# A change to a kernel

A Trainium2 kernel in Tile for eight cores. Each change is traced through the code before it is run; then its result is given, and at the end why.

## The inputs

From the reference program:

~~~python
kernel_name = 'mk_seq_postln_d1_jaxref_r8_803af0'
_drawn_inputs = setup_float32
def setup_float32(seed: int=0):
    np.random.seed(seed)
    _w = jnp.asarray
    def _L0_attn_setup():
        import jax, jax.numpy as jnp
        import numpy as np
        NUM_HEADS = 16
        HIDDEN = 128
        HEAD_DIM = HIDDEN // NUM_HEADS
        def _rope_cos_sin(S, head_dim):
            inv = 1.0 / 10000.0 ** (jnp.arange(0, head_dim, 2, dtype=jnp.float32) / head_dim)
            t = jnp.arange(S, dtype=jnp.float32)
            ang = jnp.outer(t, inv)
            return (jnp.cos(ang), jnp.sin(ang))
        def _apply_rope(x, cos, sin):
            B, S, nh, hd = x.shape
            xr = x[..., 0::2]
            xi = x[..., 1::2]
            c = cos[None, :, None, :]
            s = sin[None, :, None, :]
            or_ = xr * c - xi * s
            oi_ = xr * s + xi * c
            return jnp.stack([or_, oi_], axis=-1).reshape(B, S, nh, hd)
        key = jax.random.key(0)
        k1, k2, k3, k4, k5 = jax.random.split(key, 5)
        std = 1.0 / np.sqrt(HIDDEN)
        return {'x': jax.random.normal(k1, (2, 256, HIDDEN), dtype=jnp.float32), 'wq': jax.random.normal(k2, (HIDDEN, HIDDEN), dtype=jnp.float32) * std, 'wk': jax.random.normal(k3, (HIDDEN, HIDDEN), dtype=jnp.float32) * std, 'wv': jax.random.normal(k4, (HIDDEN, HIDDEN), dtype=jnp.float32) * std, 'wo': jax.random.normal(k5, (HIDDEN, HIDDEN), dtype=jnp.float32) * std}
    _L0_attn_in = _L0_attn_setup()
    def _L0_ffn_setup():
        import jax, jax.numpy as jnp
        import numpy as np
        key = jax.random.key(0)
        kx, kw = jax.random.split(key)
        x = jax.random.normal(kx, (32, 512, 128), dtype=jnp.float32)
        weight = jax.random.normal(kw, (128, 128), dtype=jnp.float32) * 0.01
        return {'x': x, 'weight': weight}
    _L0_ffn_in = _L0_ffn_setup()
    _d = {'L0_attn_x': _L0_attn_in['x'], 'L0_attn_wq': _L0_attn_in['wq'], 'L0_attn_wk': _L0_attn_in['wk'], 'L0_attn_wv': _L0_attn_in['wv'], 'L0_attn_wo': _L0_attn_in['wo'], 'L0_ffn_weight': _L0_ffn_in['weight']}
    _x0 = _d['L0_attn_x']
    _d['L0_attn_x'] = jax.random.normal(jax.random.fold_in(jax.random.key(0), 1), (16, 512, 128), dtype=_x0.dtype)
    del _x0
    return _d
def setup_float32(seed=0):
    import zlib
    import numpy as np
    out = dict(_drawn_inputs(seed))
    spreads = {}
    factors = {}
    for name, (base, spread) in spreads.items():
        noise = np.random.default_rng([zlib.crc32(name.encode()), seed]).standard_normal(out[name].shape)
        drawn = base * np.exp(spread * noise) if base else spread * noise
        out[name] = jnp.asarray(drawn.astype(out[name].dtype))
    for name, factor in factors.items():
        out[name] = (out[name] * factor).astype(out[name].dtype)
    return out
def setup_inputs():
    return {k: jnp.asarray(v).astype(jnp.bfloat16) for k, v in setup_float32(0).items()}
~~~

## The kernel

This version passes the check below.

~~~python
from contextlib import ExitStack
import ml_dtypes
import numpy as np
import concourse.bass as bass
from concourse import mybir
F32 = mybir.dt.float32
BF16 = mybir.dt.bfloat16
I32 = mybir.dt.int32
ALU = mybir.AluOpType
ACTF = mybir.ActivationFunctionType
AX = mybir.AxisListType
ENG = mybir.EngineType
S = 512
H = 128
NH = 16
HD = 8
EPS = 1e-5
GRP = 3
EARLY = (2, 2, 2, 2)
SHORT = 38
BLOCKS = [(0, 0, 256), (0, 256, 256), (1, 0, 256), (1, 256, 128), (1, 384, 96), (1, 480, 32)]
LAST = len(BLOCKS) - 1
NP = 16
LIMIT = 70.0
def input_shard_spec():
    return {"L0_attn_x": (("core_a", "core_b", "hbm"), None, None)}
def _consts():
    o = np.arange(128)
    inv = 1.0 / 10000.0 ** (np.arange(0, HD, 2, dtype=np.float32) / HD)
    ang = np.outer(inv[(o % HD) // 2], np.arange(S, dtype=np.float32))
    cos = np.cos(ang)
    sin = np.sin(ang) * np.where(o % 2 == 0, -1.0, 1.0)[:, None]
    kmask = np.zeros((128, 4), np.float32)
    hsum = np.zeros((128, NH), np.float32)
    for r in range(128):
        kmask[r, (r % 32) // 8] = 1.0
        hsum[r, r // 8] = 1.0
    bf = lambda v: np.ascontiguousarray(np.concatenate(v, axis=1).astype(ml_dtypes.bfloat16))
    return bf([cos[:, :256], sin[:, :256], kmask, hsum]), bf([cos[:, 256:], sin[:, 256:]])
def kernel(tc, ins, outs):
    nc = tc.nc
    x, wq, wk, wv, wo, wf = (ins[k] for k in ("L0_attn_x", "L0_attn_wq", "L0_attn_wk", "L0_attn_wv", "L0_attn_wo", "L0_ffn_weight"))
    out = outs[0]
    c0, c1 = _consts()
    c0_d = nc.inline_tensor(c0, "cst_0")
    c1_d = nc.inline_tensor(c1, "cst_1")
    scale = float(1.0 / np.sqrt(HD))
    with ExitStack() as es:
        cst = es.enter_context(tc.sbuf_pool(name="cst", bufs=1))
        work = es.enter_context(tc.sbuf_pool(name="work", bufs=2))
        pp = es.enter_context(tc.sbuf_pool(name="pp", bufs=NP))
        es.enter_context(tc.manual_schedule(engines={ENG.PE, ENG.Activation, ENG.DVE, ENG.SP, ENG.Pool}))
        c0_t = cst.tile([128, c0.shape[1]], BF16, name="c0_t")
        c1_t = cst.tile([128, c1.shape[1]], BF16, name="c1_t")
        w_t = {n: cst.tile([128, 128], BF16, name=f"w_{n}") for n in ("q", "k", "v", "o", "f")}
        x_t = cst.tile([128, 2, 4, H], BF16, name="x_t")
        nc.sync.dma_start(out=x_t[:, 0], in_=x[0].rearrange("(p t) h -> p t h", t=4))
        nc.sync.dma_start(out=w_t["k"][:], in_=wk[:, :])
        nc.sync.dma_start(out=w_t["q"][:], in_=wq[:, :])
        nc.sync.dma_start(out=c0_t[:], in_=c0_d[:, :])
        nc.sync.dma_start(out=c1_t[:], in_=c1_d[:, :])
        nc.sync.dma_start(out=x_t[:, 1], in_=x[1].rearrange("(p t) h -> p t h", t=4))
        nc.sync.dma_start(out=w_t["v"][:], in_=wv[:, :])
        nc.sync.dma_start(out=w_t["o"][:], in_=wo[:, :])
        nc.sync.dma_start(out=w_t["f"][:], in_=wf[:, :])
        tabs = [[c0_t[:, 0:256], c0_t[:, 256:512]], [c1_t[:, 0:256], c1_t[:, 256:512]]]
        kmask = c0_t[:, 512:516]
        hsum = c0_t[:, 516:532]
        ident_t = cst.tile([128, 128], BF16, name="ident_t")
        swap_t = cst.tile([128, 128], BF16, name="swap_t")
        ones_t = cst.tile([128, 128], BF16, name="ones_t")
        nhalf = cst.tile([128, 2], F32, name="nhalf")
        eps2 = cst.tile([128, 1], F32, name="eps2")
        slow = cst.tile([128, 256], mybir.dt.int16, name="slow")
        vpad = cst.tile([128, 2, 4, NH, 32], BF16, name="vpad")
        zero = cst.tile([128, 256], BF16, name="zero")
        ident, swap = ident_t[:], swap_t[:]
        one_t = cst.tile([128, 1], BF16, name="one_t")
        nc.vector.memset(one_t[:], 1.0)
        nc.vector.memset(ones_t[:], 1.0)
        nc.gpsimd.affine_select(out=ident_t[:], in_=ones_t[:], compare_op=ALU.is_equal, fill=0.0, base=0, pattern=[[-1, 128]], channel_multiplier=1)
        nc.scalar.preload_act_table_set("natural_log_exp_and_others")
        iv = ident_t[:].rearrange("p (i two) -> p i two", two=2)
        sv = swap_t[:].rearrange("p (i two) -> p i two", two=2)
        nc.vector.tensor_copy(out=sv[:, :, 0], in_=iv[:, :, 1])
        nc.vector.tensor_copy(out=sv[:, :, 1], in_=iv[:, :, 0])
        nc.gpsimd.memset(nhalf[:], -0.5)
        nc.gpsimd.memset(eps2[:], EPS * EPS)
        every = [cst.tile([min(128, qn), qn * 1024 // min(128, qn)], BF16, name=f"every{i}") for i, (_, _, qn) in enumerate(BLOCKS)]
        cc = es.enter_context(tc.collective(replica_groups=[list(range(8))], shared_outs=[e[:] for e in every], sems=len(BLOCKS)))
        vp = vpad[:].rearrange("p b k (g i) c -> p (b k) g i c", i=2)
        def ready_vpad(b):
            nc.gpsimd.memset(vpad[:, b], 0.0)
            nc.gpsimd.memset(vp[:, 4 * b:4 * b + 4, :, 0, 16:17], 1.0)
            nc.gpsimd.memset(vp[:, 4 * b:4 * b + 4, :, 1, 24:25], 1.0)
        ready_vpad(0)
        wT = cst.tile([128, 5, 128], BF16, name="wT")
        wT0 = cst.tile([128, 2, 128], BF16, name="wT0")
        nc.vector.memset(wT0[:], 0.0)
        xT = cst.tile([128, 2, S], BF16, name="xT")
        q_t = cst.tile([128, 2, S], BF16, name="q_t")
        k_t = cst.tile([128, 2, S], BF16, name="k_t")
        kz = cst.tile([128, 4, 2, S], BF16, name="kz")
        sq = cst.tile([128, 2, 2, S], BF16, name="sq")
        def mask(b, sl, a):
            nc.vector.tensor_scalar(kz[:, a, b, sl], k_t[:, b, sl], kmask[:, a:a + 1], None, ALU.mult)
        h0, h1, full = slice(0, 256), slice(256, 512), slice(0, 512)
        pools = ExitStack()
        pstb = pools.enter_context(tc.psum_pool(name="pstb", bufs=1, side="right"))
        with ExitStack() as first:
            pst = first.enter_context(tc.psum_pool(name="pst", bufs=1))
            wp = [pst.tile([128, 2, 128], BF16, name=f"wp{i}") for i in range(2)]
            pj = {i: (pst if i == 2 else pstb).tile([128, 256], F32, name=f"pj{i}") for i in (2, 3, 0, 1)}
            xh0 = [pstb.tile([128, 2, 64], BF16, name=f"xh{i}") for i in range(2)]
            def busy(n, i=2):
                nc.tensor.matmul(pj[i][:, 0:n], lhsT=one_t[:].to_broadcast([128, 128]), rhs=one_t[:].to_broadcast([128, n]), start=True, stop=True, skip_group_check=True)
            for n in [256] * 9 + [128]:
                busy(n)
            def xT_dst(hf):
                return xT[:, 0, 256 * hf:256 * hf + 256].rearrange("h (p t) -> h t p", t=4)
            def w_pair(n, w):
                for m, idn in enumerate((ident, swap)):
                    nc.tensor.transpose(wp[n][:, m], w_t[w][:], idn)
            def proj(i, w):
                nc.tensor.matmul(pj[i][:], lhsT=w, rhs=xT[:, 0, h0], start=True, stop=True)
            for t in range(4):
                nc.tensor.transpose(xh0[t // 2][:, t % 2], x_t[0:64, 0, t], ident_t[0:64, 0:64])
            w_pair(0, "k")
            nc.vector.tensor_copy(out=xT_dst(0)[:, 0:2], in_=xh0[0][:])
            nc.scalar.copy(out=xT_dst(0)[:, 2:4], in_=xh0[1][:])
            nc.vector.tensor_copy(out=wT0[:].rearrange("h m (j c) -> h m j c", j=4)[:, :, :, 0:8], in_=wp[0][:].rearrange("h m (j c) -> h m j c", j=4)[:, :, :, 0:8])
            w_pair(1, "q")
            busy(240, 3)
            proj(1, wT0[:, 1])
            proj(0, wT0[:, 0])
            nc.vector.tensor_copy(out=wT[:, 2:4], in_=wp[1][:])
            proj(3, wT[:, 3])
            proj(2, wT[:, 2])
            nc.vector.tensor_copy(out=wT[:, 0:2], in_=wp[0][:])
            ev = work.tile([128, 3, 2, 256], BF16, name="ev")
            ta = work.tile([128, 3, 256], BF16, name="ta")
            tb = work.tile([128, 3, 256], BF16, name="tb")
            nc.scalar.copy(out=ev[:, 0, 0], in_=pj[0][:])
            nc.scalar.copy(out=ev[:, 1, 0], in_=pj[2][:])
            nc.vector.tensor_mul(tb[:, 0], pj[1][:], tabs[0][1])
            nc.vector.tensor_mul(tb[:, 1], pj[3][:], tabs[0][1])
            nc.vector.tensor_mul(ta[:, 0], ev[:, 0, 0], tabs[0][0])
            nc.vector.tensor_mul(ta[:, 1], ev[:, 1, 0], tabs[0][0])
            nc.vector.tensor_add(kz[:, 0, 0, h0], ta[:, 0], tb[:, 0])
            nc.vector.tensor_add(q_t[:, 0, h0], ta[:, 1], tb[:, 1])
            for t in range(4):
                nc.tensor.transpose(xh0[t // 2][:, t % 2], x_t[64:128, 0, t], ident_t[64:128, 64:128])
            nc.scalar.copy(out=xT_dst(1)[:, 0:2], in_=xh0[0][:])
            nc.scalar.copy(out=xT_dst(1)[:, 2:4], in_=xh0[1][:])
            proj(0, wT[:, 0])
            proj(1, wT[:, 1])
            nc.scalar.copy(out=ev[:, 2, 0], in_=pj[0][:])
            nc.scalar.copy(out=ev[:, 2, 1], in_=pj[1][:])
            nc.vector.tensor_mul(ta[:, 2], ev[:, 2, 0], tabs[0][0])
            nc.vector.tensor_mul(tb[:, 2], ev[:, 2, 1], tabs[0][1])
            nc.vector.tensor_add(k_t[:, 0, h0], ta[:, 2], tb[:, 2])
            mask(0, h0, 1)
        ready_vpad(1)
        nc.gpsimd.memset(zero[:], 0.0)
        nc.gpsimd.memset(slow[:], 0)
        ps0 = es.enter_context(tc.psum_pool(name="ps0", bufs=1))
        pools.close()
        ps1 = es.enter_context(tc.psum_pool(name="ps1", bufs=1))
        pacc = es.enter_context(tc.psum_pool(name="pacc", bufs=1))
        pm = es.enter_context(tc.psum_pool(name="pm", bufs=1))
        def rope_half(dst, n, b, hf, bank):
            sl = (h0, h1)[hf]
            pa = bank([128, 2, 256], F32)
            for m in range(2):
                nc.tensor.matmul(pa[:, m], lhsT=wT[:, n + m], rhs=xT[:, b, sl], start=True, stop=True, skip_group_check=True)
            t1 = work.tile([128, 2, 256], BF16, name="t1")
            for m in range(2):
                nc.vector.tensor_mul(t1[:, m], pa[:, m], tabs[hf][m])
            nc.vector.tensor_add(dst[:, b, sl], t1[:, 0], t1[:, 1])
        def square(eng, n, b):
            src = (q_t, k_t)[n]
            eng.tensor_tensor(out=sq[:, n, b], in0=src[:, b], in1=src[:, b], op=ALU.mult)
        def wv_t(bank):
            t = bank([128, 1024], BF16)
            nc.tensor.transpose(t[:, 0:128], w_t["v"][:], ident)
            nc.vector.tensor_copy(out=wT[:, 4], in_=t[:, 0:128])
        def x1_t(bank):
            t = bank([128, 1024], BF16)
            for i in range(4):
                nc.tensor.transpose(t[:, i * 128:(i + 1) * 128], x_t[:, 1, i], ident)
            nc.vector.tensor_copy(out=xT[:, 1].rearrange("h (p t) -> h t p", t=4), in_=t[:, 0:512].rearrange("h (t p) -> h t p", t=4))
        def vproj(b, bank):
            pv = bank([128, S], F32)
            for kt in range(4):
                nc.tensor.matmul(pv[:, kt * 128:(kt + 1) * 128], lhsT=xT[:, b, kt * 128:(kt + 1) * 128], rhs=wT[:, 4], start=True, stop=True, skip_group_check=True)
            for i in range(2):
                src = pv[:].rearrange("p (g i d) -> p g i d", i=2, d=8)[:, :, i]
                dst = vpad[:, b].rearrange("p k (g i) c -> p (k g) i c", i=2)[:, :, i, 8 * i:8 * i + 8]
                nc.vector.tensor_copy(out=dst, in_=src)
        r1 = cst.tile([128, 2, 128], BF16, name="r1")
        r2 = cst.tile([128, 2, 128], BF16, name="r2")
        mT = cst.tile([128, 128], BF16, name="mT")
        wop = cst.tile([128, 2, 4, 32], BF16, name="wop")
        mm = cst.tile([128, 128], BF16, name="mm")
        cen = cst.tile([128, 128], BF16, name="cen")
        def ffn_a():
            s1 = work.tile([128, 128], BF16, name="s1")
            s2 = work.tile([128, 128], BF16, name="s2")
            nc.gpsimd.tensor_single_scalar(s1[:], w_t["f"][:], 0.0, ALU.is_gt)
            nc.gpsimd.tensor_single_scalar(s2[:], w_t["f"][:], 0.0, ALU.is_lt)
            nc.gpsimd.tensor_tensor(out=s1[:], in0=s1[:], in1=s2[:], op=ALU.subtract)
            nc.gpsimd.memset(wop[:], 0.0)
            nc.gpsimd.tensor_copy(out=wop[:, :, :, 0:16], in_=w_t["o"][:].rearrange("h (j p c) -> h p j c", p=2, c=16))
            nc.gpsimd.tensor_tensor(out=mT[:], in0=s1[:], in1=ident, op=ALU.add)
        def ffn_b(bank):
            nc.gpsimd.tensor_scalar(cen[:], ident, -1.0 / 128.0, None, ALU.add)
            nc.gpsimd.tensor_scalar(r1[:, 1], ident, -1.0 / 128.0, float(np.sqrt(EPS)), ALU.add, ALU.mult)
            pt = bank([128, S], F32)
            nc.tensor.matmul(pt[:, 0:128], lhsT=mT[:], rhs=cen[:], start=True, stop=True)
            nc.vector.tensor_copy(out=mm[:], in_=pt[:, 0:128])
        def ffn_c(bank):
            pg = bank([128, S], F32)
            nc.tensor.matmul(pg[:, 0:128], lhsT=cen[:], rhs=mm[:], start=True, stop=True)
            nc.vector.tensor_copy(out=r1[:, 0], in_=pg[:, 0:128])
        def ffn_d(bank):
            ph = bank([128, S], F32)
            nc.tensor.matmul(ph[:, 0:256], lhsT=w_t["o"][:], rhs=r1[:].rearrange("p a c -> p (a c)"), start=True, stop=True)
            nc.vector.tensor_copy(out=r2[:].rearrange("p a c -> p (a c)"), in_=ph[:, 0:256])
        gst = {}
        def guard_a(bank):
            pn = bank([128, 2, 8, NH], F32)
            for n in range(2):
                for t in range(8):
                    nc.tensor.matmul(pn[:, n, t], lhsT=sq[:, n, t // 4, (t % 4) * 128:(t % 4 + 1) * 128], rhs=hsum, start=True, stop=True, skip_group_check=True)
            nm = work.tile([128, 2, NH], BF16, name="nm")
            nc.vector.tensor_reduce(out=nm[:], in_=pn[:].rearrange("p n t h -> p n h t"), axis=AX.X, op=ALU.max)
            gst["nm"] = nm
        def guard_b(bank):
            pt = bank([128, 2, 128], BF16)
            for n in range(2):
                nc.tensor.transpose(pt[0:NH, n], gst["nm"][:, n], ident)
            m2 = work.tile([128, 2], F32, name="m2")
            nc.vector.tensor_reduce(out=m2[0:NH], in_=pt[0:NH], axis=AX.X, op=ALU.max)
            m1 = work.tile([128, 1], F32, name="m1")
            big = work.tile([128, 1], BF16, name="big")
            nc.vector.tensor_tensor(out=m1[0:NH], in0=m2[0:NH, 0:1], in1=m2[0:NH, 1:2], op=ALU.mult)
            nc.vector.tensor_scalar(m1[0:NH], m1[0:NH], (LIMIT / scale) ** 2, None, ALU.is_le)
            nc.vector.tensor_scalar(big[0:NH], m1[0:NH], -1.0, 1.0, ALU.mult, ALU.add)
            gst["big"] = big
        flag = cst.tile([1, 1], I32, name="flag")
        def guard_c(bank):
            pf = bank([128, S], F32)
            nc.tensor.matmul(pf[0:1, 0:1], lhsT=gst["big"][0:NH], rhs=ones_t[0:NH, 0:1], start=True, stop=True)
            nc.vector.tensor_copy(out=flag[:], in_=pf[0:1, 0:1])
        def slow_softmax():
            onT_slow = cst.tile([128, 2, 2 * S], BF16, name="onT_slow")
            woT = cst.tile([128, 2, 128], BF16, name="sl_woT")
            qs = cst.tile([128, 128], BF16, name="sl_q")
            kr = cst.tile([128, S], BF16, name="sl_kr")
            km = cst.tile([128, 1], F32, name="sl_km")
            vs = cst.tile([128, 4, 4, 16], BF16, name="sl_v")
            pq = cst.tile([128, S], BF16, name="sl_p")
            pqT = cst.tile([128, 4, 128], BF16, name="sl_pT")
            mx = cst.tile([128, 1], F32, name="sl_m")
            sm = cst.tile([128, 1], F32, name="sl_s")
            o64 = cst.tile([128, 4, 16], BF16, name="sl_o64")
            on = cst.tile([128, 128], BF16, name="sl_on")
            nc.vector.memset(onT_slow[:], 0.0)
            osl = onT_slow[:].rearrange("p n s -> p (n s)")
            va = vpad[:].rearrange("p b k (j a) c -> p b k j a c", a=4)
            with tc.For_i(0, 4, 1) as a, tc.For_i(0, 8, 1) as bt:
                b = bt // 4
                nc.vector.tensor_copy(out=qs[:], in_=q_t[:].rearrange("p b s -> p (b s)")[:, bass.ds(bt * 128, 128)])
                nc.vector.tensor_copy(out=km[:], in_=kmask[:, bass.ds(a, 1)])
                nc.vector.tensor_copy(out=kr[:], in_=k_t[:].rearrange("p b s -> p (b s)")[:, bass.ds(b * 512, 512)])
                nc.vector.tensor_scalar(kr[:], kr[:], km[:], None, ALU.mult)
                nc.vector.tensor_copy(out=vs[:], in_=va[:, bass.ds(b, 1), :, :, bass.ds(a, 1), 0:16].rearrange("p n k j m c -> p (n k) (j m) c"))
                for j in range(4):
                    rows = slice(32 * j, 32 * j + 32)
                    sp = pm.tile([128, 512], F32, name="sl_sp", tag="M")
                    nc.tensor.matmul(sp[:], lhsT=qs[rows, :], rhs=kr[rows], start=True, stop=True)
                    nc.vector.tensor_reduce(out=mx[:], in_=sp[:], axis=AX.X, op=ALU.max)
                    nc.vector.tensor_scalar(mx[:], mx[:], -scale, None, ALU.mult)
                    nc.scalar.activation(pq[:], sp[:], ACTF.Exp, bias=mx[:], scale=scale, accum_out=sm[:])
                    pt = pm.tile([128, 4, 128], BF16, name="sl_pt", tag="M")
                    for kt in range(4):
                        nc.tensor.transpose(pt[:, kt], pq[:, kt * 128:(kt + 1) * 128], ident)
                    nc.vector.tensor_copy(out=pqT[:], in_=pt[:])
                    av = pm.tile([128, 16], F32, name="sl_av", tag="M")
                    for kt in range(4):
                        nc.tensor.matmul(av[:], lhsT=pqT[:, kt], rhs=vs[:, kt, j], start=kt == 0, stop=kt == 3)
                    nc.vector.reciprocal(sm[:], sm[:])
                    nc.vector.tensor_scalar(o64[:, j], av[:], sm[:], None, ALU.mult)
                nc.vector.memset(on[:], 0.0)
                nc.vector.tensor_copy(out=on[:].rearrange("p (j c) -> p j c", j=4)[:, :, 0:16], in_=o64[:])
                pt = pm.tile([128, 1024], BF16, name="sl_ot", tag="M")
                nc.tensor.transpose(pt[:, 0:128], on[:], ident)
                ot = osl[:, bass.ds((a // 2) * 1024 + bt * 128, 128)]
                nc.vector.tensor_tensor(out=ot, in0=ot, in1=pt[:, 0:128], op=ALU.add)
            for p in range(2):
                pt = pm.tile([128, 1024], BF16, name="sl_wo", tag="M")
                nc.tensor.transpose(pt[:, 0:128], wop[:, p].rearrange("h j c -> h (j c)"), ident)
                nc.vector.tensor_copy(out=woT[:, p], in_=pt[:, 0:128])
            with tc.For_i(0, 2, 1) as b:
                ph = pm.tile([128, 512], F32, name="sl_h", tag="M")
                for p in range(2):
                    nc.vector.tensor_copy(out=kr[:], in_=osl[:, bass.ds(p * 1024 + b * 512, 512)])
                    nc.tensor.matmul(ph[:], lhsT=woT[:, p], rhs=kr[:], start=p == 0, stop=p == 1)
                xb = xT[:].rearrange("p b s -> p (b s)")[:, bass.ds(b * 512, 512)]
                nc.vector.tensor_tensor(out=xb, in0=xb, in1=ph[:], op=ALU.add)
            nc.vector.memset(slow[:], -1)
            nc.vector.memset(q_t[:], 0.0)
            for b in range(2):
                for i in range(2):
                    nc.vector.memset(vpad[:, b].rearrange("p k (g i) c -> p (k g) i c", i=2)[:, :, i, 8 * i:8 * i + 8], 0.0)
        def guard():
            fv = nc.values_load(flag[0:1, 0:1], min_val=0, max_val=NH)
            with tc.If(fv > 0):
                slow_softmax()
        groups = []
        steps = {}
        def emit(grp, width):
            for c, pieces in enumerate(grp):
                col = 0
                for key, a, j, kt, qs, n in pieces:
                    steps.setdefault(key, []).append((len(groups), c, col, a, j, kt, qs - BLOCKS[key[0]][1], n))
                    col += n
            groups.append((grp, width))
        seq = []
        for blk, (b, q0, qn) in enumerate(BLOCKS[:-2]):
            nk = 512 // qn
            order = [(a, kp) for kp in range(4 // nk) for a in range(4)] if blk == 0 else [(a, kp) for a in range(4) for kp in range(4 // nk)]
            for a, kp in order:
                for j in range(4):
                    seq.append([((blk, a, kp), a, j, nk * kp + h, q0, qn) for h in range(nk)])
        A, B = LAST - 1, LAST
        (b, qa, na), (_, qb, nb) = BLOCKS[A], BLOCKS[B]
        FIRST = 12
        def bank_a(a, j):
            return [((A, a, 0), a, j, kt, qa, na) for kt in range(4)]
        def bank_b(j):
            return [((B, 0 if 4 * a + kt < FIRST else 1, 0), a, j, kt, qb, nb) for a in range(4) for kt in range(4)]
        for a in range(4):
            seq.insert(len(seq) - 16 + 4 * a + EARLY[a], bank_a(a, 3) + bank_b(3)[4 * a:4 * a + 4])
        while seq:
            n = 2 if len(groups) == SHORT else GRP
            emit(seq[:n], 512)
            seq = seq[n:]
        for a in range(4):
            emit([bank_a(a, j) for j in range(3)], 4 * na)
        emit([bank_b(j)[:FIRST] for j in range(3)], nb * FIRST)
        emit([bank_b(j)[FIRST:] for j in range(3)], nb * (16 - FIRST))
        G = len(groups)
        quads = sorted(steps)
        done_at = {key: max(t[0] for t in steps[key]) for key in quads}
        ptiles = {}
        acc = {}
        def scores(g):
            sp = (ps0, ps1)[g % 2].tile([128, GRP, 512], F32, name="sp", tag="S")
            p = pp.tile([128, GRP, 512], BF16, name="p", tag="P")
            ptiles[g] = p
            grp, width = groups[g]
            for h in range(16):
                for c, pieces in enumerate(grp):
                    if h >= len(pieces):
                        continue
                    key, a, j, kt, q0, n = pieces[h]
                    b = BLOCKS[key[0]][0]
                    col = sum(t[-1] for t in pieces[:h])
                    rows = slice(32 * j, 32 * j + 32)
                    nc.tensor.matmul(sp[:, c, col:col + n], lhsT=kz[rows, a, b, kt * 128:(kt + 1) * 128], rhs=q_t[rows, b, q0:q0 + n], start=True, stop=True, skip_group_check=True)
            n = len(grp)
            nc.scalar.activation(p[:, 0:n, 0:width], sp[:, 0:n, 0:width], ACTF.Exp, scale=scale)
        def av(key):
            blk = key[0]
            b, q0, qn = BLOCKS[blk]
            if blk not in acc:
                acc[blk] = (pm if blk == LAST else pacc).tile([128, 2 * qn], F32, name="acc", tag="M" if blk == LAST else "A")[:]
            for g, c, col, a, j, kt, q, n in sorted(steps[key], key=lambda t: (t[3], t[5], t[4])):
                dst = acc[blk].rearrange("p (a q) -> p a q", a=2)[32 * j:32 * j + 32, a // 2]
                pt = ptiles[g][:, c, col:col + n]
                vt = vpad[:, b, kt, 4 * j + a]
                flags = dict(start=a % 2 == 0 and kt == 0, stop=a % 2 == 1 and kt == 3, skip_group_check=True, tile_position=(0, 32 * j))
                if blk == LAST:
                    nc.tensor.matmul(dst, lhsT=pt, rhs=vt, **flags)
                else:
                    nc.tensor.matmul(dst[:, q:q + n], lhsT=vt, rhs=pt, **flags)
        class Norm:
            def __init__(self, blk, name, transposed=False):
                self.n = n = BLOCKS[blk][2] // 32
                self.acc = acc[blk].rearrange("p (a q) -> p a q", a=2)
                if transposed:
                    self.tt = self.acc.unsqueeze(2)
                else:
                    self.tt = work.tile([128, 2, n, 32], F32, name=f"tt{name}")[:]
                self.rec = work.tile([128, 2, n, 2], F32, name=f"rec{name}")
                self.pad = work.tile([128, n, 32], BF16, name=f"pad{name}")
                self.onT = work.tile([128, 32 * n], BF16, name=f"onT{name}")
            def t1(self, ps_):
                nc.vector.transpose(out=self.tt[:, ps_].rearrange("p a n c -> p (a n c)"), in_=self.acc[:, ps_].rearrange("p a q -> p (a q)"))
            def inv(self, ps_):
                nc.vector.reciprocal(self.rec[:, ps_], self.tt[:, ps_, :, 16:32:8])
            def mul(self, p):
                nc.vector.tensor_mul(
                    self.pad[:, :, 16 * p:16 * p + 16].rearrange("p n (i d) -> p n i d", i=2),
                    self.tt[:, p, :, 0:16].rearrange("p n (i d) -> p n i d", i=2),
                    self.rec[:, p].unsqueeze(3).to_broadcast([128, self.n, 2, 8]),
                )
            def t2(self):
                nc.vector.transpose(out=self.onT[:], in_=self.pad[:].rearrange("p n c -> p (n c)"))
        both = slice(0, 2)
        def send(k, res):
            b, q0, qn = BLOCKS[k]
            recv = cc.sems[k]
            ev = every[k][:]
            inc = cc.remote_dma_broadcast_einops(ev, res, remote_sem=recv, repeat="R (a t) f -> S (R a) (t f)", sizes={"t": 8})
            cc.wait_inc(recv, inc, acquire=[ev])
            ov = out.rearrange("(r b) s h -> b r s h", b=2)[b][:, q0:q0 + qn].rearrange("r (a t) h -> r a (t h)", a=ev.shape[0] // 8)
            nc.sync.dma_start(out=ov, in_=ev)
        def post_stages(blk):
            b, q0, qn = BLOCKS[blk]
            T = qn // 128
            tk = {}
            nm = Norm(blk, str(qn))
            onT = nm.onT
            nm.t1(both)
            def s_b():
                assert guard_done[0]
                nm.inv(both)
                nm.mul(0)
                nm.mul(1)
                nm.t2()
                if blk < 2:
                    nc.vector.copy_predicated(onT[:], slow[:], zero[:])
            def s_e(t):
                if t == 0:
                    tk["u"] = pm.tile([128, T, 2, 128], F32, name="u", tag="M")
                    tk["st6"] = work.tile([128, T, 6], F32, name="st6")
                    tk["mv"] = work.tile([128, T, 2], F32, name="mv")
                u, st6, mv = tk["u"], tk["st6"], tk["mv"]
                o2 = u[:, t].rearrange("p a c -> p (a c)")
                nc.tensor.matmul(o2, lhsT=xT[:, b, q0 + t:q0 + qn:T], rhs=r1[:].rearrange("p a c -> p (a c)"), start=True, stop=False, skip_group_check=True)
                nc.tensor.matmul(o2, lhsT=onT[:, t::T], rhs=r2[:].rearrange("p a c -> p (a c)"), start=False, stop=True, skip_group_check=True)
                nc.vector.bn_stats(st6[:, t], o2)
                nc.vector.bn_aggr(mv[:, t], st6[:, t])
                if t < T - 1:
                    return
                vv = work.tile([128, T], F32, name="vv")
                rs = work.tile([128, T], F32, name="rs")
                uc = work.tile([128, T, 128], F32, name="uc")
                nc.vector.tensor_copy(out=uc[:], in_=u[:, :, 0])
                nc.vector.tensor_scalar(vv[:], mv[:, :, 1], 2.0, EPS * EPS, ALU.mult, ALU.add)
                nc.gpsimd.tensor_tensor(out=rs[:], in0=vv[:], in1=nhalf[:, 0:T], op=ALU.pow)
                tk["rs"] = rs
                tk["uc"] = uc
            def s_f():
                uc, rs = tk["uc"], tk["rs"]
                res = cst.tile([128, T, 128], BF16, name=f"res{blk}")
                for t in range(T):
                    nc.vector.tensor_scalar(res[:, t], uc[:, t], rs[:, t:t + 1], None, ALU.mult)
                send(blk, res[:].rearrange("p t c -> p (t c)"))
            st = [(0, (0.75 if blk < 2 else 0.45) + 0.5 * T, 0, 0, 0, s_b)]
            for t in range(T):
                st.append((0.43, 0.5 if t < T - 1 else 0.7 + 0.2 * T, 0, t == 0, t == T - 1, lambda t=t: s_e(t)))
            st.append((0, 0.2 * T, 0, 0, 0, s_f))
            return st
        us = {}
        def early(k):
            b, q0, qn = BLOCKS[k]
            if k == LAST:
                us[k] = (ps0, ps1)[G % 2].tile([128, GRP, 512], F32, name="ul1", tag="S")[0:qn, 0, 0:256]
            else:
                us[k] = pacc.tile([128, 256], F32, name="ul0", tag="A")[0:qn]
            nc.tensor.matmul(us[k], lhsT=xT[:, b, q0:q0 + qn], rhs=r1[:].rearrange("p a c -> p (a c)"), start=True, stop=False, skip_group_check=True)
        def proj(k, nm):
            nc.tensor.matmul(us[k], lhsT=nm.onT[:], rhs=r2[:].rearrange("p a c -> p (a c)"), start=False, stop=True, skip_group_check=True)
        def finish(k):
            u, n = us[k], BLOCKS[k][2]
            usq = work.tile([n, 256], BF16, name=f"usq{k}")
            var = work.tile([n, 1], F32, name=f"varl{k}")
            ln = work.tile([n, 1], F32, name=f"lnl{k}")
            rs = work.tile([n, 1], F32, name=f"rsl{k}")
            nc.scalar.activation(usq[:], u, ACTF.Square, scale=float(np.sqrt(1.0 / 128.0)), accum_out=var[:])
            nc.scalar.activation(ln[:], var[:], ACTF.Ln, bias=eps2[0:n])
            nc.scalar.activation(rs[:], ln[:], ACTF.Exp, scale=-0.5)
            res = cst.tile([n, 128], BF16, name=f"resl{k}")
            if k == LAST:
                nc.scalar.activation(res[:], u[:, 0:128], ACTF.Copy, scale=rs[:])
            else:
                nc.vector.tensor_scalar(res[:], u[:, 0:128], rs[:], None, ALU.mult)
            send(k, res[:])
        def pool_mask(hf):
            for a in range(4):
                sl = (h0, h1)[hf]
                nc.gpsimd.tensor_scalar(kz[:, a, 1, sl], k_t[:, 1, sl], kmask[:, a:a + 1], None, ALU.mult)
        def bank_m(shape, dt):
            return pm.tile(shape, dt, name="bm", tag="M")
        def bank_a(shape, dt):
            return pacc.tile(shape, dt, name="ba", tag="A")
        def many(f, *fs):
            def run(bank):
                f(bank)
                for g in fs:
                    g()
            return run
        def rope(*a):
            return lambda bank: rope_half(*a, bank)
        def masks(*ms):
            return lambda: [mask(*m) for m in ms]
        def sqr(eng, n, b):
            return lambda: square(eng, n, b)
        setup = [
            (0.427, 0.70, 0.40, 0, 2, many(rope(k_t, 0, 0, 1), masks((0, h0, 2)))),
            (0.427, 0.65, 0.40, 0, 4, many(x1_t, masks((0, h0, 3), (0, h1, 0)))),
            (0.11, 0.15, 0.20, 0, 5, many(wv_t, ffn_a, masks((0, h1, 1)), sqr(nc.gpsimd, 1, 0))),
            (0.427, 0.70, 0.40, 0, 7, many(rope(k_t, 0, 1, 0), masks((0, h1, 2)))),
            (0.427, 0.70, 0.40, 0, 8, many(rope(k_t, 0, 1, 1), sqr(nc.gpsimd, 1, 1), masks((0, h1, 3)))),
            (0.427, 0.70, 0.20, 0, 20, rope(q_t, 2, 1, 0)),
            (0.427, 0.70, 0.20, 0, 20, many(rope(q_t, 2, 1, 1), sqr(nc.gpsimd, 0, 1))),
            (0.427, 0.70, 0.53, 0, 9, many(rope(q_t, 2, 0, 1), sqr(nc.vector, 0, 0))),
            (0.427, 0.70, 0, 0, 20, lambda bank: vproj(0, bank)),
            (0.427, 0.70, 0, 0, 20, lambda bank: vproj(1, bank)),
            (0.43, 0.40, 0, 0, 20, guard_a),
            (0.11, 0.25, 0, 0, 20, ffn_b),
            (0.213, 0.40, 0.55, 0, 20, guard_b),
            (0.11, 0.15, 0, 0, 20, ffn_c),
            (0.03, 0.10, 0, 1, 20, many(guard_c, lambda: pool_mask(0), lambda: pool_mask(1))),
            (0.427, 0.65, 0, 0, 20, ffn_d),
        ]
        AV_ROOM = 0.3
        TWO = 10
        GC = 14
        need = {i: (t[3], t[4]) for i, t in enumerate(setup)}
        setup = [(pe, d1, d2, 1, 1, f) for pe, d1, d2, _, _, f in setup]
        todo = list(quads)
        clk = {"pe": 0.0, "dve": 0.0, "m": 0.0, "a": 0.0, "acc": 0.0}
        end = {-2: 0.0, -1: 0.0}
        chains = [[0.0, list(setup)]]
        guard_at = [None]
        guard_done = [False]
        mode = [""]
        def pe_cost(kind, base):
            return base + (0.109 if mode[0] != kind else 0.0)
        def which(chain):
            n = len(need) - len(chain[1])
            if chain is chains[0] and n < TWO and clk["a"] < clk["m"]:
                return "a"
            return "m"
        def run_stage(chain):
            setting = chain is chains[0]
            n = len(need) - len(chain[1])
            k = which(chain)
            pe, d1, d2, use, free, f = chain[1].pop(0)
            if pe:
                clk["pe"] = max(clk["pe"], chain[0], clk[k] if use else 0.0) + pe_cost("F", pe)
                mode[0] = "F"
            if setting:
                f(bank_a if k == "a" else bank_m)
            else:
                f()
            clk["dve"] = max(clk["dve"], clk["pe"] + 0.2 if pe else chain[0]) + d1
            if use:
                clk[k] = 1e9
            if free:
                clk[k] = clk["dve"] + 0.1
            clk["dve"] += d2
            if setting:
                chain[0] = 0.0
                if n == TWO - 1:
                    clk["acc"] = clk["dve"] + 0.2
                if n == GC:
                    guard_at[0] = clk["dve"] + 0.4
                elif n + 1 in need and need[n + 1][0]:
                    chain[0] = clk["dve"] + 0.2
            else:
                chain[0] = clk["dve"] + 0.2
                nxt = chain[1][0] if chain[1] else None
                if nxt and not nxt[0]:
                    chain[0] += 0.8
        nA = []
        def after_av(key):
            blk = key[0]
            if blk == LAST - 1 and key[1] == 1:
                nA.append(Norm(blk, "A"))
                nA[0].t1(slice(0, 1))
                nA[0].inv(slice(0, 1))
                nA[0].mul(0)
            if blk < LAST - 1 and quads[quads.index(key) + 1][0] != blk:
                clk["dve"] = max(clk["dve"], clk["pe"] + 0.2) + 0.7
                clk["acc"] = clk["dve"] + 0.2
                chains.append([clk["dve"] + 0.25, post_stages(blk)])
        def s_cost(g):
            return {512: 0.427, 384: 0.32}.get(groups[g][1], 0.25)
        TAIL = 3
        def av_ready(g):
            if len(todo) <= TAIL or len(need) - len(chains[0][1]) < TWO:
                return False
            blk, a, kp = todo[0]
            if a == 0 and clk["acc"] > clk["pe"]:
                return False
            return done_at[todo[0]] <= g - 2 and (blk < 2 or guard_done[0])
        by_hand = {G - 4: ["post", (A, 0, 0)], G - 3: [(A, 1, 0), "post"], G - 2: [(A, 3, 0)], G - 1: []}
        for g in range(G):
            while chains[0][1] and need[len(need) - len(chains[0][1])][1] <= g:
                run_stage(chains[0])
            clk["pe"] = max(clk["pe"], end[g - 2] + 0.1) + pe_cost("S", s_cost(g))
            mode[0] = "S"
            scores(g)
            end[g] = max(end[g - 1], clk["pe"] + 0.2) + 0.051 + len(groups[g][0]) * groups[g][1] / 1200.0
            limit = end[g] - 0.32 - (s_cost(g + 1) if g + 1 < G else 0.0)
            if not guard_done[0] and guard_at[0] is not None and guard_at[0] <= clk["pe"] + 0.1:
                guard()
                guard_done[0] = True
                clk["pe"] += 1.0
                end[g] += 0.3
                continue
            if g in by_hand:
                for what in by_hand[g]:
                    if what == "post":
                        chains[-1][1].pop(0)[5]()
                    else:
                        while todo[0] <= what:
                            q = todo.pop(0)
                            av(q)
                            after_av(q)
                continue
            while True:
                done = False
                for chain in chains[:1] + chains[:0:-1]:
                    if not chain[1]:
                        continue
                    pe, d1, d2, use, free, f = chain[1][0]
                    if chain[0] <= clk["pe"] + 0.05 and (not use or clk[which(chain)] <= clk["pe"] + 0.05) and (pe == 0 or clk["pe"] + pe_cost("F", pe) <= limit + (0 if chain is chains[0] else 0.03)):
                        run_stage(chain)
                        done = True
                        break
                if done:
                    continue
                cost = pe_cost("A", 0.427 if not todo or todo[0][0] < A else 0.32)
                if av_ready(g) and clk["pe"] + cost <= limit - (AV_ROOM if g < 36 else 0.0):
                    q = todo.pop(0)
                    clk["pe"] += cost
                    mode[0] = "A"
                    av(q)
                    after_av(q)
                    continue
                break
        assert guard_done[0]
        nA = nA[0]
        p1 = slice(1, 2)
        nA.t1(p1)
        nA.inv(p1)
        nA.mul(1)
        early(A)
        for q in todo:
            av(q)
        nA.t2()
        nB = Norm(B, "B", transposed=True)
        nB.inv(both)
        nB.mul(0)
        nB.mul(1)
        chains[-1][1].pop(0)[5]()
        assert len(todo) == 2 and not any(chain[1] for chain in chains)
        nB.t2()
        proj(A, nA)
        early(B)
        proj(B, nB)
        finish(A)
        finish(B)
~~~

## The check

Each version is built for the chip and then run in the instruction-level simulator with its race detector on. The run must end, and the outputs must be finite and agree with the reference within bounds. A version can fail by a data race, a semaphore race, a deadlock, NaN or inf, wrong values, a read of memory that it has not written, or a refusal by the build. The simulator fills memory that was never written with NaN and refuses most reads of bytes that still belong to an earlier tile. Tile gives a tile its slot at its first write; tiles of one tag take their slots in the order in which the code first writes them, while other ready work may be reordered; a deadlock over slots is found when the kernel is built. The race detector takes semaphore waits and drains, with what follows from them, as order. Queue order serves between TensorE's matmuls and transposes, except in the row-tile case below; on another engine it does not order a compute instruction's write after an earlier compute instruction's read, whatever the distance. It also counts as data races, when nothing orders them, two engines on one PSUM bank and 32-partition quadrant, reads included; two matmuls from different row tiles of one tiling mode into one bank and quadrant; and two Pool instructions in which different Q7 cores both read or both write the same 16 partitions, the cores being counted from each operand's start partition. A wait on an engine's compute instruction covers its earlier compute instructions. Most reads of SBUF or PSUM bytes last written under another tensor's name are refused, padding included.

## Change 1, to the kernel above

~~~diff
--- before.py
+++ after.py
@@ -375,7 +375,7 @@
             blk = key[0]
             b, q0, qn = BLOCKS[blk]
             if blk not in acc:
-                acc[blk] = (pm if blk == LAST else pacc).tile([128, 2 * qn], F32, name="acc", tag="M" if blk == LAST else "A")[:]
+                acc[blk] = pacc.tile([128, 2 * qn], F32, name="acc", tag="A")[:]
             for g, c, col, a, j, kt, q, n in sorted(steps[key], key=lambda t: (t[3], t[5], t[4])):
                 dst = acc[blk].rearrange("p (a q) -> p a q", a=2)[32 * j:32 * j + 32, a // 2]
                 pt = ptiles[g][:, c, col:col + n]
@@ -432,14 +432,16 @@
                 nm.t2()
                 if blk < 2:
                     nc.vector.copy_predicated(onT[:], slow[:], zero[:])
-            def s_e(t):
+            def s_x(t):
                 if t == 0:
                     tk["u"] = pm.tile([128, T, 2, 128], F32, name="u", tag="M")
                     tk["st6"] = work.tile([128, T, 6], F32, name="st6")
                     tk["mv"] = work.tile([128, T, 2], F32, name="mv")
+                o2 = tk["u"][:, t].rearrange("p a c -> p (a c)")
+                nc.tensor.matmul(o2, lhsT=xT[:, b, q0 + t:q0 + qn:T], rhs=r1[:].rearrange("p a c -> p (a c)"), start=True, stop=False, skip_group_check=True)
+            def s_e(t):
                 u, st6, mv = tk["u"], tk["st6"], tk["mv"]
                 o2 = u[:, t].rearrange("p a c -> p (a c)")
-                nc.tensor.matmul(o2, lhsT=xT[:, b, q0 + t:q0 + qn:T], rhs=r1[:].rearrange("p a c -> p (a c)"), start=True, stop=False, skip_group_check=True)
                 nc.tensor.matmul(o2, lhsT=onT[:, t::T], rhs=r2[:].rearrange("p a c -> p (a c)"), start=False, stop=True, skip_group_check=True)
                 nc.vector.bn_stats(st6[:, t], o2)
                 nc.vector.bn_aggr(mv[:, t], st6[:, t])
@@ -460,8 +462,13 @@
                     nc.vector.tensor_scalar(res[:, t], uc[:, t], rs[:, t:t + 1], None, ALU.mult)
                 send(blk, res[:].rearrange("p t c -> p (t c)"))
             st = [(0, (0.75 if blk < 2 else 0.45) + 0.5 * T, 0, 0, 0, s_b)]
+            if T == 1:
+                return [s_b, lambda: s_x(0), lambda: s_e(0), s_f]
+            def s_xe(t):
+                s_x(t)
+                s_e(t)
             for t in range(T):
-                st.append((0.43, 0.5 if t < T - 1 else 0.7 + 0.2 * T, 0, t == 0, t == T - 1, lambda t=t: s_e(t)))
+                st.append((0.43, 0.5 if t < T - 1 else 0.7 + 0.2 * T, 0, t == 0, t == T - 1, lambda t=t: s_xe(t)))
             st.append((0, 0.2 * T, 0, 0, 0, s_f))
             return st
         us = {}
@@ -470,7 +477,7 @@
             if k == LAST:
                 us[k] = (ps0, ps1)[G % 2].tile([128, GRP, 512], F32, name="ul1", tag="S")[0:qn, 0, 0:256]
             else:
-                us[k] = pacc.tile([128, 256], F32, name="ul0", tag="A")[0:qn]
+                us[k] = pm.tile([128, 256], F32, name="ul0", tag="M")[0:qn]
             nc.tensor.matmul(us[k], lhsT=xT[:, b, q0:q0 + qn], rhs=r1[:].rearrange("p a c -> p (a c)"), start=True, stop=False, skip_group_check=True)
         def proj(k, nm):
             nc.tensor.matmul(us[k], lhsT=nm.onT[:], rhs=r2[:].rearrange("p a c -> p (a c)"), start=False, stop=True, skip_group_check=True)
@@ -578,6 +585,7 @@
                 if nxt and not nxt[0]:
                     chain[0] += 0.8
         nA = []
+        late = []
         def after_av(key):
             blk = key[0]
             if blk == LAST - 1 and key[1] == 1:
@@ -585,7 +593,9 @@
                 nA[0].t1(slice(0, 1))
                 nA[0].inv(slice(0, 1))
                 nA[0].mul(0)
-            if blk < LAST - 1 and quads[quads.index(key) + 1][0] != blk:
+            if blk == LAST - 2 and key == quads[-9]:
+                late.extend(post_stages(blk))
+            elif blk < LAST - 2 and quads[quads.index(key) + 1][0] != blk:
                 clk["dve"] = max(clk["dve"], clk["pe"] + 0.2) + 0.7
                 clk["acc"] = clk["dve"] + 0.2
                 chains.append([clk["dve"] + 0.25, post_stages(blk)])
@@ -599,7 +609,7 @@
             if a == 0 and clk["acc"] > clk["pe"]:
                 return False
             return done_at[todo[0]] <= g - 2 and (blk < 2 or guard_done[0])
-        by_hand = {G - 4: ["post", (A, 0, 0)], G - 3: [(A, 1, 0), "post"], G - 2: [(A, 3, 0)], G - 1: []}
+        by_hand = {G - 4: ["post", (A, 0, 0)], G - 3: [(A, 1, 0), "post"], G - 2: ["post", (A, 3, 0)], G - 1: []}
         for g in range(G):
             while chains[0][1] and need[len(need) - len(chains[0][1])][1] <= g:
                 run_stage(chains[0])
@@ -617,7 +627,7 @@
             if g in by_hand:
                 for what in by_hand[g]:
                     if what == "post":
-                        chains[-1][1].pop(0)[5]()
+                        late.pop(0)()
                     else:
                         while todo[0] <= what:
                             q = todo.pop(0)
@@ -659,8 +669,8 @@
         nB.inv(both)
         nB.mul(0)
         nB.mul(1)
-        chains[-1][1].pop(0)[5]()
-        assert len(todo) == 2 and not any(chain[1] for chain in chains)
+        late.pop(0)()
+        assert len(todo) == 2 and not late and not any(chain[1] for chain in chains)
         nB.t2()
         proj(A, nA)
         early(B)
~~~

### Trace

1. The hunks in order.
 - `av`: the accumulator of block 5 moves from `pm` tag "M" to `pacc` tag "A", shape [128, 64] F32.
 - `post_stages`: the first matmul of `s_e` becomes `s_x`, which also allocates `u` (tag "M"), `st6` and `mv`.
 - The end of `post_stages`: for T == 1 it returns four plain functions; otherwise `s_xe` runs `s_x` then `s_e`.
 - `early`: `us[4]` moves from `pacc` tag "A" to `pm` tag "M", [128, 256] F32.
 - `late = []` is new. `after_av` calls `late.extend(post_stages(blk))` for block 3 at `key == quads[-9]`; the old branch is limited to `blk < LAST - 2`.
 - `by_hand` gains a "post" at G - 2; "post" now pops `late`; the tail pops `late` once and asserts it is empty.

2. Block 5's accumulator in `pacc`. At the tail, `nA.t1(p1)`, `nA.inv(p1)` and `nA.mul(1)` precede `for q in todo: av(q)`. With `Norm(blk, "A")` not transposed, only `t1` reads acc 4, copying it to SBUF `tt`. So the last reader of acc 4 is written before the first write of acc 5, and with one slot of tag "A" the new tile waits for that reader. No later instruction of acc 4 exists, since (4,3,0) is taken by hand at G - 2. No slot cycle comes from here. `nB` reads acc 5 directly in PSUM: `self.tt[:, ps_, :, 16:32:8]`, one PSUM tensor input, and in `mul` `tt` is in PSUM while `rec` is in SBUF. That is legal.

3. `us[4]` in "M". The previous "M" tile is block 3's `u`. Its readers are `bn_stats` and the `uc` copy, both inside `s_e(0)`. With `late` = [s_b, s_x, s_e, s_f], the pops fall as G - 4: s_b, G - 3: s_x, G - 2: s_e, tail: s_f. `s_f` reads `uc` and `rs`, in SBUF, never `u`. So `u` is finished with before `early(4)` writes. `finish(4)` reads `us[4]` last, and no later "M" tile is allocated. This closes.

4. The `s_x`/`s_e` split for T = 2 (blocks 0 to 2). `s_xe(0)` allocates `u`, issues the start matmul, then the stop matmul and the statistics; `s_xe(1)` does the same for t = 1. The instruction order matches the old `s_e`. For T = 1 the start matmul sits at G - 3 and the stop matmul at G - 2. Does another group open in that bank between? The scores write `ps0`/`ps1`, the attention outputs write `pacc`, and nothing else allocates "M" there. The flagged bits stay as `s_x` left them, so the accumulation holds.

5. The count of pops: four functions, pops at G - 4, G - 3, G - 2 and the tail. `not late` holds at the end provided `late` is filled before G - 4. The old code already needed block 3's chain at G - 4, with three tuples for three pops, so (3,3,0) was taken before G - 4. The new `after_av` does not change `clk` before that point, so (3,1,0), which comes earlier, is also taken in time. After (3,3,0) `clk["acc"]` is no longer raised for block 3; could (4,0,0) then go early? `done_at` of (4,0,0) is at least G - 6, since the last six groups are four for A and two for B, and `done_at <= g - 2` gives g >= G - 4, where `by_hand` rules. So no.

6. Which key is `quads[-9]`? Keys are sorted.
 - Block 5: `0 if 4 * a + kt < FIRST else 1` gives (5,0,0) and (5,1,0): indices -2 and -1.
 - Block 4: (4,a,0), a = 0..3: indices -6 to -3.
 - Block 3: qn = 128, nk = 512 // 128 = 4, `range(4 // nk)` has one kp, so (3,a,0), a = 0..3: indices -10 to -7.
 So -7 is (3,3,0), -8 is (3,2,0) and -9 is (3,1,0). The old condition, next key in another block, was (3,3,0). The new call fires two keys earlier.

7. Does anything at that call touch the accumulator at once? `post_stages` runs `nm = Norm(blk, str(qn))`, then `nm.t1(both)` in its own body, not inside a stage. `t1` issues `nc.vector.transpose(... in_=self.acc[:, ps_]...)` with `both = slice(0, 2)`. Acc 3 is [128, 256] F32, viewed as (a 2)(q 128), so the transpose reads columns 0..255.

8. What has been written then? `av` writes `dst = acc[blk]...[32 * j:32 * j + 32, a // 2]`. Key (3,0,0): a = 0, half 0, columns 0..127, all four j. Key (3,1,0): a = 1, half 0 again, ending with stop at kt = 3. Half 1, columns 128..255, is written only by a = 2 and a = 3, from (3,2,0) and (3,3,0), which are taken after `after_av((3,1,0))`. Could ordering save it? Tile tracks dependencies by written order: the read is coded before those writes, so those writes are held behind it as a write after a read. The read can never move behind them.

9. What sits in those bytes? Tag "A" has one slot; the preceding tile is block 2's acc, [128, 512] F32, which covered the same columns under another tensor's name. The first matmul of acc 3 claims the slot and writes only half 0. The Trainium skill (PSUM page) says `first_mm` clears bits, not data, and leaves bytes that the matmul does not write holding old data. So columns 128..255 still belong to the earlier tile, and the check refuses reading them. Even without a refusal, `tt[:, 1]` would be stale, and block 3's heads with a = 2, 3 would be wrong, because no second `t1` exists for block 3.

10. Is this met before any other failure? The build proceeds: shapes are unchanged, pops and asserts agree (step 5), and slots show no cycle (steps 2, 3). The `t1` read of acc 3 is ordered after its own matmuls and before the later ones, so no race precedes it.

11. Weighing: one certain fault, on every schedule: the transpose of both halves of block 3's accumulator is issued after (3,1,0), when half 1 has not been written under that tile and holds block 2's accumulator. Wrong values would follow only if the read were allowed. The forecast is a refused read of stale bytes in the simulator.

Verdict before the run: it reads memory that it has not written, or goes out of bounds (chance of passing: 3 in 100).

### Result

The version read memory that it had not written, or went out of bounds.

~~~text
concourse.bass_interp.WorkerFailure: Worker process crashed during simulation: 2 (exit code 1), 3 (exit code 1), 4 (exit code 1), 6 (exit code 1), 7 (exit code 1), 8 (exit code 1)
Worker 2 raised RuntimeError: Attempt to read data for psum tensor acc_1176 (id: 82) accessed memory that's potentially conflicting with
- acc_975 (line 378, id: 72)
(The other workers' errors are in this exception's `raised`, and on stderr.)
~~~

## Trying a fix

Steps 6 to 9 found this fault. The message's acc_1176 (id 82) fits block 3's accumulator, and acc_975 (line 378, id 72) block 2's, whose bytes remain in half 1. The repair must issue `post_stages` after (3,3,0), which is `quads[-7]`.

~~~diff
--- before.py
+++ after.py
@@ -594,5 +594,5 @@
                 nA[0].inv(slice(0, 1))
                 nA[0].mul(0)
-            if blk == LAST - 2 and key == quads[-9]:
+            if blk == LAST - 2 and key == quads[-7]:
                 late.extend(post_stages(blk))
             elif blk < LAST - 2 and quads[quads.index(key) + 1][0] != blk:
~~~

After (3,3,0) both halves of block 3's accumulator are written, so `t1(both)` reads only its own tile. The `late` branch leaves `clk` alone, so the schedule that already built stays, and (3,3,0) still precedes G - 4: four pops meet four functions. What remains is anything the crash hid: the split group in "M", `us[4]` in "M" and block 5's accumulator in "A". Their slots and readers close in order, so a pass is expected. Chance of passing: 92 in 100.

The patched version passed the check.

The pass confirms that `quads[-7]` cures the fault: `t1(both)` follows both halves' writes. No extra order is added beyond that read's need. The `s_x`/`s_e` split, both accumulator moves and the four `late` pops stay and passed together, none tested alone; the patched version was not run on a chip. Only the trigger two keys earlier is given up, and the printed code shows no other place to mend.

## Why change 1 failed

The rule is the check's: most reads of bytes still belonging to an earlier tile are refused. The original kernel was protected by `quads[quads.index(key) + 1][0] != blk`, which within block 3 holds only at (3,3,0), after both halves are written.

A chip would be harmed (not run): half 1 would give block 2's values, and no second `t1` replaces them.

The trace in hindsight. Steps 6 to 9 decided it, and they hold. The recount gives the same numbers: indices -10 to -7 for block 3, two keys early, four pops for four functions. Step 5 rested partly on the old code's pops rather than on a run of the cost model; the patched version's pass, with its `not late` assertion, bears out the pop count, and the absence of a slot deadlock agrees with steps 2 and 3. The trace named no second fault, and the run showed none.

To carry over. When a change picks the trigger for reading an accumulator by a position counted from the end of a list, list the keys there and check that every half the reader covers has been written by the key chosen, noting which reads run when the stages are built rather than when they are popped.
